# A change to a kernel

A Trainium2 kernel in Tile for eight cores. Each change is traced through the code before it is run; then its result is given, and at the end why.

## The inputs

From the reference program:

~~~python
kernel_name = 'mk_prb_d1_jaxref_r4_3993e7'
~~~

The reference program's inputs, by name, type and shape, before any split over the cores:

~~~text
L0_attn_x: bfloat16 [4, 1024, 256]
L0_attn_W_in: bfloat16 [1024, 256]
L0_attn_conv_w: bfloat16 [512, 1, 4]
L0_attn_conv_b: bfloat16 [512]
L0_attn_W_x: bfloat16 [32, 512]
L0_attn_B_log: bfloat16 [512, 16]
L0_attn_W_out: bfloat16 [256, 512]
L0_attn_ln_g: bfloat16 [256]
L0_attn_ln_b: bfloat16 [256]
L0_ffn_weight: bfloat16 [256, 256]
L0_ffn_bias: bfloat16 [256]
~~~

## The kernel

This version passes the check below.

~~~python
import numpy as np
import ml_dtypes
import concourse.bass as bass
from concourse import mybir
from concourse.libnrt import PhysicalAddress, logical_to_physical_core_id
from concourse.kernels.custom_comms.operand import get_peer_info
F32 = mybir.dt.float32
BF = mybir.dt.bfloat16
F16 = mybir.dt.float16
I16 = mybir.dt.int16
A = mybir.AluOpType
AF = mybir.ActivationFunctionType
X = mybir.AxisListType.X
ET = mybir.EngineType
P = 128
D = 256
DI = 512
NT = 4
TOK = 512
DECAY = 0.95
EPS = 1e-5
GROUPS = [list(range(8))]
def input_shard_spec():
    return {"L0_attn_x": (("core_a", "core_b"), None, None)}
def _consts():
    p = np.arange(P)[:, None].astype(np.float64)
    t = np.arange(P)[None, :].astype(np.float64)
    lt = np.where(t >= p, DECAY ** np.maximum(t - p, 0), 0.0)
    wcs = np.zeros((P, NT, 32))
    for s in range(NT):
        for i in range(NT):
            end = TOK - 1 if i == 0 else P * i - 1
            age = end - (P * s + np.arange(P))
            wcs[:, s, i] = np.where(age >= 0, DECAY ** np.maximum(age, 0).astype(np.float64), 0.0)
    sel = np.zeros((P, TOK))
    for j in range(4):
        for i in range(1, NT):
            sel[32 * j + i, P * i : P * (i + 1)] = DECAY ** (np.arange(P) + 1.0)
    big = np.concatenate([lt, wcs.reshape(P, -1), sel], axis=1)
    dec = np.zeros((2, 4, TOK))
    dec[1] = DECAY ** (np.arange(TOK) + 1.0)
    return big.astype(ml_dtypes.bfloat16), dec.astype(ml_dtypes.bfloat16)
def _peer(arm, rank):
    node_logical = arm.logical - arm.logical % 8 + rank
    pa = PhysicalAddress.from_phys(
        logical_to_physical_core_id(node_logical, arm.node_id_4), node_id=arm.node_id_4
    )
    return get_peer_info(arm.pa, pa)
def kernel(tc, ins, outs):
    nc = tc.nc
    v, g, a, pe, sp = nc.vector, nc.gpsimd, nc.scalar, nc.tensor, nc.sync
    out = outs[0]
    big_np, dec_np = _consts()
    big_d = nc.inline_tensor(big_np, "cbig")
    dec_d = nc.inline_tensor(dec_np, "cdec")
    zero_d = nc.inline_tensor(np.zeros((3, D), ml_dtypes.bfloat16), "czero")
    xin_d = ins["L0_attn_x"]
    with tc.sbuf_pool(name="sb", bufs=1) as sb, tc.psum_pool(name="ps", bufs=1) as ps:
        def unit():
            return ps.tile([P, 2, 512], F32, name="unit", tag="unit", bufs=2)
        def mm():
            return ps.tile([P, 512], F32, name="mm", tag="mm", bufs=2)
        def tr(dt=BF):
            return ps.tile([P, 1024 if dt == BF else 512], dt, name="tr", tag="tr", bufs=2)
        def t_(shape, dt, name, bufs=1):
            return sb.tile(shape, dt, name=name, bufs=bufs)
        gather = [t_([P, 8, D], BF, f"gather{i}") for i in range(NT)]
        CI = t_([P, P], BF, "CI")
        with tc.collective(replica_groups=GROUPS, shared_outs=[*(t[:] for t in gather), CI[:]], sems=5) as cc, tc.manual_schedule(
            engines={ET.PE, ET.Activation, ET.DVE, ET.Pool, ET.SP}
        ):
            csem, gsems = cc.sems[0], cc.sems[1:]
            x_sb = t_([P, NT, D], BF, "x_sb")
            xh = t_([3, D], BF, "xh")
            dec = t_([P, TOK], BF, "dec")
            blog = t_([P, 4, 16], BF, "blog")
            w_in = t_([P, 8, D], BF, "w_in")
            w_in_d = ins["L0_attn_W_in"].rearrange("(n p) d -> p n d", p=P)
            for arm in tc.SwitchCoreId([ET.SP], n=128):
                half = arm.logical % 2
                src = xin_d[0, half * TOK : half * TOK + TOK, :].rearrange("(n p) d -> p n d", p=P)
                sp.dma_start(out=x_sb[:, 0:2, :], in_=src[:, 0:2, :])
                sp.dma_start(out=blog[:], in_=ins["L0_attn_B_log"].rearrange("(n p) s -> p n s", p=P))
                sp.dma_start(out=x_sb[:, 2:4, :], in_=src[:, 2:4, :])
                sp.dma_start(out=w_in[:, 0:4, :], in_=w_in_d[:, 0:4, :])
                sp.dma_start(out=xh[:], in_=xin_d[0, TOK - 3 : TOK, :] if half else zero_d[:, :])
            w_x = t_([16, DI], BF, "w_x")
            sp.dma_start(out=w_x[:], in_=ins["L0_attn_W_x"][16:32, :])
            w_o = t_([P, 2, DI], BF, "w_o")
            sp.dma_start(out=w_o[:], in_=ins["L0_attn_W_out"].rearrange("(n p) d -> p n d", p=P))
            cw = t_([P, 4, 4], BF, "cw")
            cb = t_([P, 4], BF, "cb")
            with nc.allow_non_contiguous_dma(reason="small"):
                sp.dma_start(out=cw[:], in_=ins["L0_attn_conv_w"].rearrange("(n p) o k -> p n (o k)", p=P))
            sp.dma_start(out=w_in[:, 4:8, :], in_=w_in_d[:, 4:8, :])
            big = t_([P, big_np.shape[1]], BF, "big")
            sp.dma_start(out=big[:], in_=big_d[:, :])
            LT = big[:, 0:P]
            WCS = big[:, P : 2 * P].rearrange("p (s i) -> p s i", s=NT)
            SEL = big[:, 2 * P :]
            wf = t_([P, 2, D], BF, "wf")
            sp.dma_start(out=wf[:], in_=ins["L0_ffn_weight"].rearrange("(n p) d -> p n d", p=P))
            with nc.allow_non_contiguous_dma(reason="small"):
                sp.dma_start(out=cb[:], in_=ins["L0_attn_conv_b"].rearrange("(n p) -> p n", p=P))
            brow = t_([2, D], BF, "brow")
            sp.dma_start(out=brow[0:1, :], in_=ins["L0_ffn_bias"][:].rearrange("(o d) -> o d", o=1))
            sp.dma_start(out=brow[1:2, :], in_=ins["L0_attn_ln_b"][:].rearrange("(o d) -> o d", o=1))
            g_bc = t_([P, D], BF, "g_bc")
            sp.dma_start(
                out=g_bc[:],
                in_=ins["L0_attn_ln_g"][:].rearrange("(o d) -> o d", o=1).broadcast_to([P, D]),
            )
            for arm in tc.SwitchCoreId([ET.SP], n=128):
                sp.dma_start(out=dec[0:P:32, :], in_=dec_d[arm.logical % 2, :, :])
            a.preload_act_table(AF.Exp)
            warm = t_([P, 512], BF, "warm")
            v.memset(warm[:], 0.0)
            mhalf = t_([P, 4], F32, "mhalf")
            v.memset(mhalf[:], -0.5)
            mv = t_([P, 5, 2], F32, "mv")
            v.memset(mv[:, 4, :], 1.0)
            epsb = t_([P, 1], F32, "epsb")
            v.memset(epsb[:], EPS)
            w_xT = t_([P, 4, 32], BF, "w_xT")
            v.memset(w_xT[:], 0.0)
            bexp = t_([P, 4, 4, 32], BF, "bexp")
            v.memset(bexp[:], 0.0)
            ones2 = t_([2, P], BF, "ones2")
            v.memset(ones2[:], 1.0)
            one_sq = t_([P, P], BF, "one_sq")
            v.memset(one_sq[:], 1.0)
            ident_t = t_([P, P], BF, "ident")
            ident = ident_t[:]
            g.affine_select(
                ident, one_sq[:], pattern=[[-1, P]], compare_op=A.is_equal, fill=0.0, base=0, channel_multiplier=1
            )
            mean_t = t_([P, 2, D], BF, "mean_t")
            v.memset(mean_t[:], -1.0 / D)
            cen = t_([P, 2, D], BF, "cen")
            g.affine_select(
                cen[:],
                mean_t[:],
                pattern=[[P, 2], [-1, D]],
                compare_op=A.not_equal,
                fill=1.0 - 1.0 / D,
                base=0,
                channel_multiplier=1,
            )
            pw = mm()
            for _ in range(7):
                pe.matmul(pw[:], lhsT=warm[:, 0:P], rhs=warm[:], start=True, stop=True)
            a.activation(bexp[:, :, :, 0:16], blog[:].unsqueeze(2).to_broadcast([P, 4, 4, 16]), AF.Exp)
            a.preload_act_table(AF.Silu)
            bT = t_([P, 4, P], BF, "bT")
            pt = tr()
            for j in range(4):
                pe.transpose(pt[:, j * P : (j + 1) * P], bexp[:, j].rearrange("p c n -> p (c n)"), ident)
            a.copy(bT[:], pt[:, 0:512].rearrange("p (j c) -> p j c", j=4))
            ve = t_([P, 5], F32, "ve")
            rstd = t_([P, 5], F32, "rstd")
            nmr = t_([P, 5], F32, "nmr")
            xn = t_([P, NT, D], BF, "xn")
            xnh = t_([3, D], BF, "xnh")
            st = t_([P, 5, 6], F32, "st")
            def rsqrt(lo, hi):
                v.tensor_scalar(ve[:, lo:hi], mv[:, lo:hi, 1], EPS, None, A.add)
                g.tensor_tensor(rstd[:, lo:hi], ve[:, lo:hi], mhalf[:, 0 : hi - lo], A.pow)
            def norm(i):
                v.tensor_scalar(xn[:, i, :], x_sb[:, i, :], mv[:, i, 0:1], rstd[:, i : i + 1], A.subtract, A.mult)
            def shift(lo, hi):
                v.scalar_tensor_tensor(nmr[:, lo:hi], mv[:, lo:hi, 0], -1.0, rstd[:, lo:hi], A.mult, A.mult)
            xn32 = t_([P, NT, D], F32, "xn32")
            def fp32(i):
                a.activation(xn32[:, i, :], x_sb[:, i, :], AF.Identity, scale=rstd[:, i : i + 1], bias=nmr[:, i : i + 1])
            for i in (0, 1):
                v.bn_stats(st[:, i, :], x_sb[:, i, :])
            for i in (0, 1):
                v.bn_aggr(mv[:, i, :], st[:, i, :])
            rsqrt(0, 2)
            for i in (2, 3):
                v.bn_stats(st[:, i, :], x_sb[:, i, :])
            for i in (2, 3):
                v.bn_aggr(mv[:, i, :], st[:, i, :])
            norm(0)
            rsqrt(2, 4)
            norm(1)
            shift(0, 2)
            v.bn_stats(st[0:3, 4, :], xh[:])
            w_inT = t_([P, 2, 2 * DI], BF, "w_inT")
            def w_in_transpose(h):
                pt = tr()
                for j in range(4):
                    for k in range(2):
                        pe.transpose(
                            pt[:, k * DI + j * P : k * DI + (j + 1) * P], w_in[:, h * 4 + j, k * P : (k + 1) * P], ident
                        )
                return pt[:].rearrange("p (k e) -> p k e", k=2)
            wv = w_in_transpose(0)
            a.copy(w_inT[:, :, 0:256], wv[:, :, 0:256])
            a.copy(w_inT[:, :, 256:512], wv[:, :, 256:512])
            xnT = t_([P, 2, 3 + TOK], BF, "xnT")
            def xn_transpose(h):
                pt = tr()
                for ii in range(2):
                    for k in range(2):
                        pe.transpose(
                            pt[:, k * 256 + ii * P : k * 256 + (ii + 1) * P], xn[:, 2 * h + ii, k * P : (k + 1) * P], ident
                        )
                return pt, pt[:, 0:512].rearrange("p (k t) -> p k t", k=2)
            w_oT = t_([P, 4, D], BF, "w_oT")
            uo = unit()
            uov = uo[:].rearrange("p b (j o) -> p (b j) o", j=2)
            def w_out(j):
                for k in range(2):
                    pe.matmul(
                        uov[:, j, :], lhsT=w_o[:, k, j * P : (j + 1) * P], rhs=cen[:, k, :], start=k == 0, stop=k == 1
                    )
            diag = t_([P, 4, 4, P], BF, "diag")
            cbf = t_([P, 4], F32, "cbf")
            def taps(j):
                g.affine_select(
                    diag[:, j],
                    cw[:, j].unsqueeze(2).to_broadcast([P, 4, P]),
                    pattern=[[0, 4], [-1, P]],
                    compare_op=A.is_equal,
                    fill=0.0,
                    base=0,
                    channel_multiplier=1,
                )
            taps(0)
            pt, xv = xn_transpose(0)
            for j in range(4):
                pe.transpose(pt[:, 512 + j * 16 : 512 + (j + 1) * 16], w_x[:, j * P : (j + 1) * P], ident[0:16, 0:16])
            v.tensor_copy(xnT[:, :, 3:259], xv)
            norm(2)
            norm(3)
            shift(2, 4)
            v.bn_aggr(mv[0:3, 4, :], st[0:3, 4, :])
            v.tensor_copy(w_xT[:, :, 0:16], pt[:, 512:576].rearrange("p (j n) -> p j n", j=4))
            rsqrt(4, 5)
            w_out(0)
            w_out(1)
            fp32(0)
            taps(1)
            g.tensor_copy(cbf[:], cb[:])
            taps(2)
            taps(3)
            class Quant:
                def __init__(self, src, n, nm):
                    self.src, self.n = src, n
                    nb = n * 8
                    self.am = t_([P, nb], F32, nm + "am")
                    self.sc = t_([P, nb], F32, nm + "sc")
                    self.rs = t_([P, nb], F32, nm + "rs")
                    self.u = t_([P, nb, 32], F16, nm + "u")
                    self.m = t_([P, nb, 32], F16, nm + "m")
                    self.m2 = t_([P, nb, 32], F16, nm + "m2")
                    self.t = t_([P, nb, 32], BF, nm + "t")
                    self.q = t_([P, nb, 32], BF, nm + "q")
                    self.xd = t_([P, nb, 32], BF, nm + "xd")
                    self.d = self.xd[:].rearrange("p (n b) c -> p n (b c)", n=n)
                def scale(self, h):
                    b = slice(h * 16, h * 16 + 16)
                    s = self.src[:, h * 2 : h * 2 + 2, :].rearrange("p n (b c) -> p (n b) c", c=32)
                    yield v.tensor_reduce(self.am[:, b], s, X, A.max, apply_absolute_value=True)
                    yield v.tensor_scalar(self.sc[:, b], self.am[:, b], 1.0 / 7.5, 1e-30, A.mult, A.max)
                    yield v.reciprocal(self.rs[:, b], self.sc[:, b])
                    yield g.tensor_tensor(
                        self.u[:, b, :], s, self.rs[:, b].unsqueeze(2).to_broadcast([P, 16, 32]), A.mult
                    )
                def round(self, h):
                    b = slice(h * 16, h * 16 + 16)
                    u, m, m2, t, q = (z[:, b, :] for z in (self.u, self.m, self.m2, self.t, self.q))
                    yield v.tensor_scalar(m.bitcast(I16), u.bitcast(I16), 0x7C00, 0x0200, A.bitwise_and, A.bitwise_or)
                    yield v.tensor_scalar(m2, m, 1.5, 16.0, A.max, A.mult)
                    yield v.tensor_tensor(t, u, m2, A.add)
                    yield v.tensor_tensor(q, t, m2, A.subtract)
                    yield g.tensor_tensor(
                        self.xd[:, b, :], q, self.sc[:, b].unsqueeze(2).to_broadcast([P, 16, 32]), A.mult
                    )
            def step(n, *gens):
                for _ in range(n):
                    for q in gens:
                        next(q)
            qw, qx = Quant(wf, 2, "w"), Quant(xn32, 4, "x")
            s0, sw, s1 = qx.scale(0), qw.scale(0), qx.scale(1)
            xi = t_([P, 4, 3 + TOK], BF, "xi")
            def x_inner(h, jp):
                u = mm()
                for jj in range(2):
                    j = 2 * jp + jj
                    for k in range(2):
                        pe.matmul(
                            u[:, jj * 256 : (jj + 1) * 256],
                            lhsT=w_inT[:, k, j * P : (j + 1) * P],
                            rhs=xnT[:, k, 3 + h * 256 : 3 + (h + 1) * 256],
                            start=k == 0,
                            stop=k == 1,
                        )
                o = xi[:, 2 * jp : 2 * jp + 2, 3 + h * 256 : 3 + (h + 1) * 256]
                return o, u[:].rearrange("p (j t) -> p j t", j=2)
            A01 = x_inner(0, 0)
            pt, xv = xn_transpose(1)
            A23 = x_inner(0, 1)
            v.tensor_copy(xnT[:, :, 259:515], xv)
            w_out(2)
            v.tensor_scalar(xnh[:], xh[:], mv[0:3, 4, 0:1], rstd[0:3, 4:5], A.subtract, A.mult)
            step(1, sw)
            a.copy(*A01)
            a.copy(*A23)
            B01 = x_inner(1, 0)
            for k in range(2):
                pe.transpose(pt[:, 512 + k * 4 : 512 + k * 4 + 3], xnh[:, k * P : (k + 1) * P], ident[0:3, 0:3])
            w_out(3)
            fp32(1)
            v.tensor_copy(xnT[:, :, 0:3], pt[:, 512:520].rearrange("p (k t) -> p k t", k=2)[:, :, 0:3])
            B23 = x_inner(1, 1)
            ph = tr(F32)
            for j in range(4):
                for k in range(2):
                    pe.matmul(
                        ph[:, j * 4 : j * 4 + 3],
                        lhsT=w_inT[:, k, j * P : (j + 1) * P],
                        rhs=xnT[:, k, 0:3],
                        start=k == 0,
                        stop=k == 1,
                    )
            wvz = w_in_transpose(1)
            v.tensor_copy(*B01)
            v.tensor_copy(xi[:, :, 0:3], ph[:, 0:16].rearrange("p (j t) -> p j t", j=4)[:, :, 0:3])
            step(2, sw)
            a.copy(*B23)
            fp32(2)
            a.copy(w_inT[:, :, DI : 2 * DI], wvz)
            fp32(3)
            step(1, sw)
            step(1, s0, s1)
            step(3, s0, s1)
            sz = t_([P, 4, TOK], BF, "sz")
            def z_pair(h):
                u = unit()
                for jj in range(2):
                    j = 2 * h + jj
                    for k in range(2):
                        pe.matmul(
                            u[:, jj, :],
                            lhsT=w_inT[:, k, DI + j * P : DI + (j + 1) * P],
                            rhs=xnT[:, k, 3:],
                            start=k == 0,
                            stop=k == 1,
                        )
                a.activation(sz[:, 2 * h : 2 * h + 2, :], u[:], AF.Silu)
            XT = t_([P, 4, TOK], BF, "XT")
            Xt = t_([P, NT, DI], BF, "Xt")
            def conv(j):
                u = mm()
                for k in range(4):
                    pe.matmul(u[:], lhsT=diag[:, j, k, :], rhs=xi[:, j, k : k + TOK], start=k == 0, stop=k == 3)
                a.activation(XT[:, j, :], u[:], AF.Silu, bias=cbf[:, j : j + 1])
            def to_tokens(j):
                pt = tr()
                for i in range(NT):
                    pe.transpose(pt[:, i * P : (i + 1) * P], XT[:, j, i * P : (i + 1) * P], ident)
                v.tensor_copy(Xt[:, :, j * P : (j + 1) * P], pt[:, 0:512].rearrange("p (i c) -> p i c", i=NT))
            conv(0)
            conv(1)
            z_pair(0)
            a.copy(w_oT[:], uov[:])
            to_tokens(0)
            conv(2)
            r0, rw, r1 = qx.round(0), qw.round(0), qx.round(1)
            step(2, rw, r0)
            to_tokens(1)
            step(3, rw, r0)
            conv(3)
            step(2, r1)
            to_tokens(2)
            step(3, r1)
            uz = unit()
            def z_one(jj):
                for k in range(2):
                    pe.matmul(
                        uz[:, jj, :],
                        lhsT=w_inT[:, k, DI + (2 + jj) * P : DI + (3 + jj) * P],
                        rhs=xnT[:, k, 3:],
                        start=k == 0,
                        stop=k == 1,
                    )
            z_one(0)
            to_tokens(3)
            z_one(1)
            a.activation(sz[:, 2:4, :], uz[:], AF.Silu)
            wdT = t_([P, 2, D], BF, "wdT")
            xdT = t_([P, 2, TOK], BF, "xdT")
            fx = t_([P, NT, D], BF, "fx")
            def xd_transpose(h):
                hs = slice(h * 256, (h + 1) * 256)
                pt = tr()
                for ii in range(2):
                    for k in range(2):
                        pe.transpose(
                            pt[:, k * 256 + ii * P : k * 256 + (ii + 1) * P],
                            qx.d[:, 2 * h + ii, k * P : (k + 1) * P],
                            ident,
                        )
                a.copy(xdT[:, :, hs], pt[:, 0:512].rearrange("p (k t) -> p k t", k=2))
            def ffn(h):
                u = mm()
                for ii in range(2):
                    i = 2 * h + ii
                    o = u[:, ii * D : (ii + 1) * D]
                    pe.matmul(o, lhsT=ident, rhs=x_sb[:, i, :], start=True, stop=False)
                    pe.matmul(o, lhsT=ones2[:], rhs=brow[:], start=False, stop=False)
                    for k in range(2):
                        pe.matmul(o, lhsT=xdT[:, k, i * P : (i + 1) * P], rhs=wdT[:, k, :], start=False, stop=k == 1)
                return fx[:, 2 * h : 2 * h + 2, :], u[:].rearrange("p (i o) -> p i o", i=2)
            pS = tr(F32)
            for s in range(NT):
                for j in range(4):
                    pe.matmul(
                        pS[32 * j : 32 * j + 32, 0:P],
                        lhsT=WCS[:, s, :],
                        rhs=Xt[:, s, j * P : (j + 1) * P],
                        start=s == 0,
                        stop=s == NT - 1,
                        tile_position=(0, 32 * j),
                    )
            Sev = t_([P, P], BF, "Sev")
            v.tensor_copy(Sev[:], pS[:, 0:P])
            for arm in tc.SwitchCoreId([ET.Pool], n=256):
                to = _peer(arm, (arm.logical % 8) ^ 1)
                cc.remote_dma(
                    CI[:],
                    Sev[:],
                    remote_sem=csem,
                    pid=to.peer_pid,
                    routing_id=to.peer_routing_id,
                    dma_engine_mask=to.peer_dma_mask,
                )
            cc.wait_inc(csem, 16, acquire=[CI[:]])
            pC = tr(F32)
            for j in range(4):
                for c in range(4):
                    pe.matmul(
                        pC[32 * c : 32 * c + 32, 0:P],
                        lhsT=w_xT[:, j, :],
                        rhs=XT[:, j, c * P : (c + 1) * P],
                        start=j == 0,
                        stop=j == 3,
                        tile_position=(0, 32 * c),
                    )
            pt = tr()
            for k in range(2):
                for n in range(2):
                    pe.transpose(pt[:, k * D + n * P : k * D + (n + 1) * P], qw.d[:, n, k * P : (k + 1) * P], ident)
            a.copy(wdT[:], pt[:, 0:512].rearrange("p (k o) -> p k o", k=2))
            xd_transpose(0)
            sCT = t_([P, P], BF, "sCT")
            v.tensor_copy(sCT[:], pC[:, 0:P])
            G = t_([P, 4, TOK], BF, "G")
            uy = [mm(), mm(), tr(F32), tr(F32)]
            for j in range(4):
                for c in range(4):
                    pe.matmul(
                        uy[c][:, j * P : (j + 1) * P],
                        lhsT=bT[32 * c : 32 * c + 16, j, :],
                        rhs=sCT[32 * c : 32 * c + 16, :],
                        start=True,
                        stop=True,
                        tile_position=(32 * c, 0),
                    )
            yb = t_([P, 2, 4, P], BF, "yb")
            for c in range(2):
                a.copy(yb[:, c], uy[c + 2][:].rearrange("p (j t) -> p j t", j=4))
            def cb_gate(c):
                cs = slice(c * P, (c + 1) * P)
                yc = uy[c][:].rearrange("p (j t) -> p j t", j=4) if c < 2 else yb[:, c - 2]
                v.tensor_tensor(G[:, :, cs], yc, sz[:, :, cs], A.mult)
            for c in range(4):
                cb_gate(c)
            a.preload_act_table(AF.Sqrt)
            uh = [unit(), unit()]
            def enter(lhsT, rhs, n, first):
                for j in range(4):
                    q = slice(32 * j, 32 * j + n)
                    pe.matmul(
                        uh[j // 2][:, j % 2, :],
                        lhsT=lhsT[q, :],
                        rhs=rhs[q, :],
                        start=first,
                        stop=not first,
                        tile_position=(32 * j, 0),
                    )
            enter(Sev, SEL, 4, True)
            for j in range(4):
                for i in range(NT):
                    pe.matmul(
                        uh[j // 2][:, j % 2, i * P : (i + 1) * P],
                        lhsT=Xt[:, i, j * P : (j + 1) * P],
                        rhs=LT,
                        start=False,
                        stop=False,
                    )
            enter(CI, dec, 1, False)
            f0 = ffn(0)
            xd_transpose(1)
            a.copy(*f0)
            y = t_([P, 4, TOK], BF, "y")
            res = t_([P, NT, D], BF, "res")
            ssq = t_([P, NT], F32, "ssq")
            sd = t_([P, NT], F32, "sd")
            rs2 = t_([P, NT], F32, "rs2")
            outv = out.rearrange("b (h i p) d -> i p (b h) d", h=2, i=NT, p=P)
            def gate(c):
                cs = slice(c * P, (c + 1) * P)
                for jp in range(2):
                    v.tensor_tensor(
                        y[:, 2 * jp : 2 * jp + 2, cs], uh[jp][:, :, cs], G[:, 2 * jp : 2 * jp + 2, cs], A.mult
                    )
            po = {}
            def project(i):
                po[i] = (tr(F32) if i < 2 else mm())[:, 0:D]
                pe.matmul(po[i], lhsT=ident, rhs=xn[:, i, :], start=True, stop=False)
                for j in range(4):
                    pe.matmul(po[i], lhsT=y[:, j, i * P : (i + 1) * P], rhs=w_oT[:, j, :], start=False, stop=j == 3)
            def var2(i):
                junk = t_([P, D], BF, "junk", 2)
                one = slice(i, i + 1)
                a.activation(junk[:], po[i], AF.Square, scale=1.0 / 16.0, accum_out=ssq[:, one])
                a.activation(sd[:, one], ssq[:, one], AF.Sqrt, bias=epsb[:])
                v.reciprocal(rs2[:, one], sd[:, one])
            def norm2(i):
                t1 = t_([P, D], BF, "t1", 2)
                t2 = t_([P, D], BF, "t2", 2)
                a.activation(t1[:], po[i], AF.Identity, scale=rs2[:, i : i + 1])
                v.tensor_tensor(t2[:], t1[:], g_bc[:], A.mult)
                v.tensor_tensor(res[:, i, :], t2[:], fx[:, i, :], A.add)
            def send(i):
                for arm in tc.SwitchCoreId([ET.Pool, ET.SP], n=256):
                    rank = arm.logical % 8
                    if rank == 0:
                        cc.wait_inc(gsems[i], 8 * 4 + 16 * 3, acquire=[gather[i][:]])
                        sp.dma_start(out=outv[i][:, 0, :], in_=res[:, i, :])
                        sp.dma_start(out=outv[i][:, 1:8, :], in_=gather[i][:, 1:8, :])
                    else:
                        to = _peer(arm, 0)
                        cc.remote_dma(
                            gather[i][:, rank, :],
                            res[:, i, :],
                            remote_sem=gsems[i],
                            pid=to.peer_pid,
                            routing_id=to.peer_routing_id,
                            dma_engine_mask=to.peer_dma_mask,
                        )
            gate(0)
            project(0)
            gate(1)
            f1 = ffn(1)
            var2(0)
            gate(2)
            project(1)
            norm2(0)
            send(0)
            a.copy(*f1)
            project(2)
            var2(1)
            gate(3)
            project(3)
            for i in range(1, NT):
                norm2(i)
                send(i)
                if i < 3:
                    var2(i + 1)
~~~

## The check

Each version is built for the chip and then run in the instruction-level simulator with its race detector on. The run must end, and the outputs must be finite and agree with the reference within bounds. A version can fail by a data race, a semaphore race, a deadlock, NaN or inf, wrong values, a read of memory that it has not written, or a refusal by the build. The simulator fills memory that was never written with NaN and refuses most reads of bytes that still belong to an earlier tile. Tile gives a tile its slot at its first write; tiles of one tag take their slots in the order in which the code first writes them, while other ready work may be reordered; a deadlock over slots is found when the kernel is built.

## Change 1, to the kernel above

~~~diff
--- before.py
+++ after.py
@@ -56,8 +56,10 @@
     zero_d = nc.inline_tensor(np.zeros((3, D), ml_dtypes.bfloat16), "czero")
     xin_d = ins["L0_attn_x"]
     with tc.sbuf_pool(name="sb", bufs=1) as sb, tc.psum_pool(name="ps", bufs=1) as ps:
-        def unit():
-            return ps.tile([P, 2, 512], F32, name="unit", tag="unit", bufs=2)
+        def ba():
+            return ps.tile([P, 512], F32, name="ba", tag="ba", bufs=2)
+        def bb():
+            return ps.tile([P, 512], F32, name="bb", tag="bb", bufs=2)
         def mm():
             return ps.tile([P, 512], F32, name="mm", tag="mm", bufs=2)
         def tr(dt=BF):
@@ -170,7 +172,10 @@
             def shift(lo, hi):
                 v.scalar_tensor_tensor(nmr[:, lo:hi], mv[:, lo:hi, 0], -1.0, rstd[:, lo:hi], A.mult, A.mult)
             xn32 = t_([P, NT, D], F32, "xn32")
-            def fp32(i):
+            def fp32(i, pool=False):
+                if pool:
+                    g.tensor_scalar(xn32[:, i, :], x_sb[:, i, :], mv[:, i, 0:1], rstd[:, i : i + 1], A.subtract, A.mult)
+                    return
                 a.activation(xn32[:, i, :], x_sb[:, i, :], AF.Identity, scale=rstd[:, i : i + 1], bias=nmr[:, i : i + 1])
             for i in (0, 1):
                 v.bn_stats(st[:, i, :], x_sb[:, i, :])
@@ -186,6 +191,8 @@
             norm(1)
             shift(0, 2)
             v.bn_stats(st[0:3, 4, :], xh[:])
+            v.bn_aggr(mv[0:3, 4, :], st[0:3, 4, :])
+            rsqrt(4, 5)
             w_inT = t_([P, 2, 2 * DI], BF, "w_inT")
             def w_in_transpose(h):
                 pt = tr()
@@ -207,13 +214,14 @@
                             pt[:, k * 256 + ii * P : k * 256 + (ii + 1) * P], xn[:, 2 * h + ii, k * P : (k + 1) * P], ident
                         )
                 return pt, pt[:, 0:512].rearrange("p (k t) -> p k t", k=2)
+            def w_out_evac(h):
+                a.copy(w_oT[:, 2 * h : 2 * h + 2, :], uo[h][:].rearrange("p (j o) -> p j o", j=2))
             w_oT = t_([P, 4, D], BF, "w_oT")
-            uo = unit()
-            uov = uo[:].rearrange("p b (j o) -> p (b j) o", j=2)
+            uo = [ba(), ba()]
             def w_out(j):
                 for k in range(2):
                     pe.matmul(
-                        uov[:, j, :], lhsT=w_o[:, k, j * P : (j + 1) * P], rhs=cen[:, k, :], start=k == 0, stop=k == 1
+                        uo[j // 2][:, (j % 2) * D : (j % 2 + 1) * D], lhsT=w_o[:, k, j * P : (j + 1) * P], rhs=cen[:, k, :], start=k == 0, stop=k == 1
                     )
             diag = t_([P, 4, 4, P], BF, "diag")
             cbf = t_([P, 4], F32, "cbf")
@@ -234,10 +242,9 @@
             v.tensor_copy(xnT[:, :, 3:259], xv)
             norm(2)
             norm(3)
+            v.tensor_scalar(xnh[:], xh[:], mv[0:3, 4, 0:1], rstd[0:3, 4:5], A.subtract, A.mult)
             shift(2, 4)
-            v.bn_aggr(mv[0:3, 4, :], st[0:3, 4, :])
             v.tensor_copy(w_xT[:, :, 0:16], pt[:, 512:576].rearrange("p (j n) -> p j n", j=4))
-            rsqrt(4, 5)
             w_out(0)
             w_out(1)
             fp32(0)
@@ -285,8 +292,7 @@
             qw, qx = Quant(wf, 2, "w"), Quant(xn32, 4, "x")
             s0, sw, s1 = qx.scale(0), qw.scale(0), qx.scale(1)
             xi = t_([P, 4, 3 + TOK], BF, "xi")
-            def x_inner(h, jp):
-                u = mm()
+            def x_inner(h, jp, u):
                 for jj in range(2):
                     j = 2 * jp + jj
                     for k in range(2):
@@ -299,22 +305,19 @@
                         )
                 o = xi[:, 2 * jp : 2 * jp + 2, 3 + h * 256 : 3 + (h + 1) * 256]
                 return o, u[:].rearrange("p (j t) -> p j t", j=2)
-            A01 = x_inner(0, 0)
+            A01 = x_inner(0, 0, mm())
             pt, xv = xn_transpose(1)
-            A23 = x_inner(0, 1)
+            A23 = x_inner(0, 1, mm())
             v.tensor_copy(xnT[:, :, 259:515], xv)
             w_out(2)
-            v.tensor_scalar(xnh[:], xh[:], mv[0:3, 4, 0:1], rstd[0:3, 4:5], A.subtract, A.mult)
+            a.copy(*A01)
+            pt = tr()
+            for k in range(2):
+                pe.transpose(pt[:, k * 4 : k * 4 + 3], xnh[:, k * P : (k + 1) * P], ident[0:3, 0:3])
+            v.tensor_copy(xnT[:, :, 0:3], pt[:, 0:8].rearrange("p (k t) -> p k t", k=2)[:, :, 0:3])
             step(1, sw)
-            a.copy(*A01)
             a.copy(*A23)
-            B01 = x_inner(1, 0)
-            for k in range(2):
-                pe.transpose(pt[:, 512 + k * 4 : 512 + k * 4 + 3], xnh[:, k * P : (k + 1) * P], ident[0:3, 0:3])
-            w_out(3)
-            fp32(1)
-            v.tensor_copy(xnT[:, :, 0:3], pt[:, 512:520].rearrange("p (k t) -> p k t", k=2)[:, :, 0:3])
-            B23 = x_inner(1, 1)
+            B01 = x_inner(1, 0, bb())
             ph = tr(F32)
             for j in range(4):
                 for k in range(2):
@@ -325,31 +328,31 @@
                         start=k == 0,
                         stop=k == 1,
                     )
-            wvz = w_in_transpose(1)
-            v.tensor_copy(*B01)
+            B23 = x_inner(1, 1, bb())
+            w_out(3)
+            a.copy(*B01)
             v.tensor_copy(xi[:, :, 0:3], ph[:, 0:16].rearrange("p (j t) -> p j t", j=4)[:, :, 0:3])
             step(2, sw)
-            a.copy(*B23)
+            v.tensor_copy(*B23)
+            fp32(1)
             fp32(2)
-            a.copy(w_inT[:, :, DI : 2 * DI], wvz)
-            fp32(3)
+            fp32(3, pool=True)
             step(1, sw)
-            step(1, s0, s1)
-            step(3, s0, s1)
+            step(1, s0)
+            step(1, s1)
+            step(3, s0)
+            w_out_evac(0)
             sz = t_([P, 4, TOK], BF, "sz")
-            def z_pair(h):
-                u = unit()
-                for jj in range(2):
-                    j = 2 * h + jj
-                    for k in range(2):
-                        pe.matmul(
-                            u[:, jj, :],
-                            lhsT=w_inT[:, k, DI + j * P : DI + (j + 1) * P],
-                            rhs=xnT[:, k, 3:],
-                            start=k == 0,
-                            stop=k == 1,
-                        )
-                a.activation(sz[:, 2 * h : 2 * h + 2, :], u[:], AF.Silu)
+            def z(j, u):
+                for k in range(2):
+                    pe.matmul(
+                        u[:],
+                        lhsT=w_inT[:, k, DI + j * P : DI + (j + 1) * P],
+                        rhs=xnT[:, k, 3:],
+                        start=k == 0,
+                        stop=k == 1,
+                    )
+                a.activation(sz[:, j, :], u[:], AF.Silu)
             XT = t_([P, 4, TOK], BF, "XT")
             Xt = t_([P, NT, DI], BF, "Xt")
             def conv(j):
@@ -362,48 +365,45 @@
                 for i in range(NT):
                     pe.transpose(pt[:, i * P : (i + 1) * P], XT[:, j, i * P : (i + 1) * P], ident)
                 v.tensor_copy(Xt[:, :, j * P : (j + 1) * P], pt[:, 0:512].rearrange("p (i c) -> p i c", i=NT))
+            r0, rw, r1 = qx.round(0), qw.round(0), qx.round(1)
             conv(0)
+            wvz = w_in_transpose(1)
+            a.copy(w_inT[:, :, DI : 2 * DI], wvz)
             conv(1)
-            z_pair(0)
-            a.copy(w_oT[:], uov[:])
+            step(1, rw, s1)
+            step(1, rw, s1)
+            step(1, s1)
             to_tokens(0)
             conv(2)
-            r0, rw, r1 = qx.round(0), qw.round(0), qx.round(1)
-            step(2, rw, r0)
+            step(2, rw)
             to_tokens(1)
-            step(3, rw, r0)
+            step(4, r0)
+            w_out_evac(1)
             conv(3)
-            step(2, r1)
+            step(1, rw)
+            step(1, r0)
+            z(0, bb())
             to_tokens(2)
-            step(3, r1)
-            uz = unit()
-            def z_one(jj):
-                for k in range(2):
-                    pe.matmul(
-                        uz[:, jj, :],
-                        lhsT=w_inT[:, k, DI + (2 + jj) * P : DI + (3 + jj) * P],
-                        rhs=xnT[:, k, 3:],
-                        start=k == 0,
-                        stop=k == 1,
-                    )
-            z_one(0)
             to_tokens(3)
-            z_one(1)
-            a.activation(sz[:, 2:4, :], uz[:], AF.Silu)
+            step(5, r1)
+            z(1, bb())
             wdT = t_([P, 2, D], BF, "wdT")
             xdT = t_([P, 2, TOK], BF, "xdT")
             fx = t_([P, NT, D], BF, "fx")
-            def xd_transpose(h):
-                hs = slice(h * 256, (h + 1) * 256)
+            def xd_transpose():
                 pt = tr()
-                for ii in range(2):
+                for i in range(NT):
                     for k in range(2):
                         pe.transpose(
-                            pt[:, k * 256 + ii * P : k * 256 + (ii + 1) * P],
-                            qx.d[:, 2 * h + ii, k * P : (k + 1) * P],
-                            ident,
+                            pt[:, k * TOK + i * P : k * TOK + (i + 1) * P], qx.d[:, i, k * P : (k + 1) * P], ident
                         )
-                a.copy(xdT[:, :, hs], pt[:, 0:512].rearrange("p (k t) -> p k t", k=2))
+                a.copy(xdT[:], pt[:].rearrange("p (k t) -> p k t", k=2))
+            def wd_transpose():
+                pt = tr()
+                for k in range(2):
+                    for n in range(2):
+                        pe.transpose(pt[:, k * D + n * P : k * D + (n + 1) * P], qw.d[:, n, k * P : (k + 1) * P], ident)
+                a.copy(wdT[:], pt[:, 0:512].rearrange("p (k o) -> p k o", k=2))
             def ffn(h):
                 u = mm()
                 for ii in range(2):
@@ -438,6 +438,7 @@
                     dma_engine_mask=to.peer_dma_mask,
                 )
             cc.wait_inc(csem, 16, acquire=[CI[:]])
+            z(2, ba())
             pC = tr(F32)
             for j in range(4):
                 for c in range(4):
@@ -449,15 +450,10 @@
                         stop=j == 3,
                         tile_position=(0, 32 * c),
                     )
-            pt = tr()
-            for k in range(2):
-                for n in range(2):
-                    pe.transpose(pt[:, k * D + n * P : k * D + (n + 1) * P], qw.d[:, n, k * P : (k + 1) * P], ident)
-            a.copy(wdT[:], pt[:, 0:512].rearrange("p (k o) -> p k o", k=2))
-            xd_transpose(0)
+            z(3, ba())
             sCT = t_([P, P], BF, "sCT")
             v.tensor_copy(sCT[:], pC[:, 0:P])
-            G = t_([P, 4, TOK], BF, "G")
+            G = t_([P, 4, 4, P], BF, "G")
             uy = [mm(), mm(), tr(F32), tr(F32)]
             for j in range(4):
                 for c in range(4):
@@ -473,56 +469,61 @@
             for c in range(2):
                 a.copy(yb[:, c], uy[c + 2][:].rearrange("p (j t) -> p j t", j=4))
             def cb_gate(c):
-                cs = slice(c * P, (c + 1) * P)
                 yc = uy[c][:].rearrange("p (j t) -> p j t", j=4) if c < 2 else yb[:, c - 2]
-                v.tensor_tensor(G[:, :, cs], yc, sz[:, :, cs], A.mult)
+                e = v if c < 3 else g
+                e.tensor_tensor(G[:, c], yc, sz[:, :, c * P : (c + 1) * P], A.mult)
+            cb_gate(0)
+            cb_gate(1)
+            cb_gate(3)
+            uh = [bb(), bb(), ba(), ba()]
             for c in range(4):
-                cb_gate(c)
-            a.preload_act_table(AF.Sqrt)
-            uh = [unit(), unit()]
-            def enter(lhsT, rhs, n, first):
+                q = slice(32 * c, 32 * c + 1)
+                pe.matmul(
+                    uh[c][:], lhsT=warm[q, 0:P], rhs=warm[q, :], start=True, stop=False, tile_position=(32 * c, 0)
+                )
+            def enter(lhsT, rhs, n, last):
+                for r in range(4):
+                    for j in range(4):
+                        c = (j + r) % 4
+                        if c == 0 and not last:
+                            continue
+                        q = slice(32 * j, 32 * j + n)
+                        pe.matmul(
+                            uh[c][:, j * P : (j + 1) * P],
+                            lhsT=lhsT[q, :],
+                            rhs=rhs[q, c * P : (c + 1) * P],
+                            start=False,
+                            stop=last,
+                            tile_position=(32 * j, 0),
+                        )
+            enter(Sev, SEL, 4, False)
+            for c in range(NT):
                 for j in range(4):
-                    q = slice(32 * j, 32 * j + n)
-                    pe.matmul(
-                        uh[j // 2][:, j % 2, :],
-                        lhsT=lhsT[q, :],
-                        rhs=rhs[q, :],
-                        start=first,
-                        stop=not first,
-                        tile_position=(32 * j, 0),
-                    )
-            enter(Sev, SEL, 4, True)
-            for j in range(4):
-                for i in range(NT):
-                    pe.matmul(
-                        uh[j // 2][:, j % 2, i * P : (i + 1) * P],
-                        lhsT=Xt[:, i, j * P : (j + 1) * P],
+                    pe.matmul(
+                        uh[c][:, j * P : (j + 1) * P],
+                        lhsT=Xt[:, c, j * P : (j + 1) * P],
                         rhs=LT,
                         start=False,
                         stop=False,
                     )
-            enter(CI, dec, 1, False)
-            f0 = ffn(0)
-            xd_transpose(1)
-            a.copy(*f0)
-            y = t_([P, 4, TOK], BF, "y")
+            wd_transpose()
+            xd_transpose()
+            enter(CI, dec, 1, True)
+            a.preload_act_table(AF.Sqrt)
+            y = t_([P, NT, 4, P], BF, "y")
             res = t_([P, NT, D], BF, "res")
             ssq = t_([P, NT], F32, "ssq")
             sd = t_([P, NT], F32, "sd")
             rs2 = t_([P, NT], F32, "rs2")
             outv = out.rearrange("b (h i p) d -> i p (b h) d", h=2, i=NT, p=P)
             def gate(c):
-                cs = slice(c * P, (c + 1) * P)
-                for jp in range(2):
-                    v.tensor_tensor(
-                        y[:, 2 * jp : 2 * jp + 2, cs], uh[jp][:, :, cs], G[:, 2 * jp : 2 * jp + 2, cs], A.mult
-                    )
+                v.tensor_tensor(y[:, c], uh[c][:].rearrange("p (j t) -> p j t", j=4), G[:, c], A.mult)
             po = {}
             def project(i):
-                po[i] = (tr(F32) if i < 2 else mm())[:, 0:D]
+                po[i] = (bb() if i < 2 else ba())[:, 0:D]
                 pe.matmul(po[i], lhsT=ident, rhs=xn[:, i, :], start=True, stop=False)
                 for j in range(4):
-                    pe.matmul(po[i], lhsT=y[:, j, i * P : (i + 1) * P], rhs=w_oT[:, j, :], start=False, stop=j == 3)
+                    pe.matmul(po[i], lhsT=y[:, i, j], rhs=w_oT[:, j, :], start=False, stop=j == 3)
             def var2(i):
                 junk = t_([P, D], BF, "junk", 2)
                 one = slice(i, i + 1)
@@ -530,10 +531,8 @@
                 a.activation(sd[:, one], ssq[:, one], AF.Sqrt, bias=epsb[:])
                 v.reciprocal(rs2[:, one], sd[:, one])
             def norm2(i):
-                t1 = t_([P, D], BF, "t1", 2)
                 t2 = t_([P, D], BF, "t2", 2)
-                a.activation(t1[:], po[i], AF.Identity, scale=rs2[:, i : i + 1])
-                v.tensor_tensor(t2[:], t1[:], g_bc[:], A.mult)
+                v.scalar_tensor_tensor(t2[:], po[i], rs2[:, i : i + 1], g_bc[:], A.mult, A.mult)
                 v.tensor_tensor(res[:, i, :], t2[:], fx[:, i, :], A.add)
             def send(i):
                 for arm in tc.SwitchCoreId([ET.Pool, ET.SP], n=256):
@@ -554,16 +553,19 @@
                         )
             gate(0)
             project(0)
+            cb_gate(2)
+            f0 = ffn(0)
             gate(1)
-            f1 = ffn(1)
             var2(0)
+            project(1)
+            a.copy(*f0)
             gate(2)
-            project(1)
             norm2(0)
             send(0)
+            f1 = ffn(1)
+            var2(1)
+            project(2)
             a.copy(*f1)
-            project(2)
-            var2(1)
             gate(3)
             project(3)
             for i in range(1, NT):
~~~

### Trace

1. Hunks, in order.
 - `unit` (2 slots of 2 banks) becomes `ba` and `bb`, each 2 slots of 1 bank.
 - `fp32` gains a Pool form.
 - `bn_aggr` and `rsqrt(4, 5)` for the halo move up; the `xnh` write moves up.
 - `uo` becomes two `ba` tiles, with `w_out_evac(h)`.
 - `x_inner` takes its tile as an argument; B01 and B23 use `bb`. The `xnh` transposes get their own `tr` tile.
 - `z(j, u)` replaces `z_pair`/`z_one`. The quantiser steps are redistributed.
 - `xd_transpose` does all four tiles; `wd_transpose` is new and moves later.
 - `G` and `y` become [P, 4, 4, P], chunk first. `cb_gate(3)` goes to Pool.
 - `uh` becomes four one-bank tiles by token chunk, opened by zero matmuls. `enter` rotates row tiles over banks.
 - `project` uses `bb`/`ba`; `norm2` is fused; the tail is reordered.

2. PSUM space: ba 2 + bb 2 + mm 2 + tr 2 = 8 banks, exactly the eight present. [P, 512] F32 is 2 KiB, one bank.

3. Slots of `bb`, under the program order that `manual_schedule` fixes: B01, B23, z0, z1, uh0, uh1, po0, po1. z0 needs B01 freed: `a.copy(*B01)` stands earlier. z1 needs `v.tensor_copy(*B23)`, also earlier. uh0 and uh1 need the two Silu reads. po0 needs uh0, read last by `gate(0)`, printed before `project(0)`; po1 needs `gate(1)`, printed before `project(1)`. No cycle.

4. Slots of `ba`: uo0, uo1, z2, z3, uh2, uh3, po2, po3. `w_out_evac(0)` and `w_out_evac(1)` both precede `z(2, ba())`. uh2 and uh3 follow the Silu reads. `gate(2)` precedes `project(2)`, and `gate(3)` precedes `project(3)`.

5. Slots of `mm`: pw, A01, A23, conv 0 to 3, uy0, uy1, f0, f1. f0 takes uy0's slot, freed by `cb_gate(0)`; f1 takes uy1's, freed by `cb_gate(1)`. Both gates come before the `uh` block, so neither ffn blocks PE.

6. Slots of `tr`: is the new halo tile safe? It needs the slot of `xn_transpose(0)`, whose readers are the `xnT[:, :, 3:259]` copy and the `w_xT` copy, both earlier on DVE. `ph` needs `xn_transpose(1)`, read by the 259:515 copy before it. wvz takes the halo tile's slot, read by the `xnT[:, :, 0:3]` copy. Later, uy2 and uy3 follow pS and pC, freed by the Sev and sCT copies. The wd and xd tiles follow the two `yb` copies. All readers precede.

7. Halo values: `bn_stats(st[0:3, 4, :], xh[:])` is directly followed by `bn_aggr`, then `rsqrt(4, 5)`, then `xnh` after `norm(3)`. `mv[:, 4, :]` was set to 1.0, so ve[3:128, 4] is defined. The transposes write three bf16 columns at 0 and at 4. The Trainium skill's PSUM page says a 2-byte transpose pads an odd last slot with zero; that is column 3 or 7, and only `[:, :, 0:3]` is read.

8. Does `w_out(3)` destroy `w_out(2)`? Both share uo[1] with `start=True`. `start` clears bits and not data, and group 2 is finished, so its columns 0:256 stand.

9. Quantiser counts. sw: 1 + 2 + 1 = 4 of 4. s0: 1 + 3 = 4. s1: 1 + 1 + 1 + 1 = 4. rw: 1 + 1 + 2 + 1 = 5. r0: 4 + 1 = 5. r1: 5. No generator is exhausted and none is left short. Are inputs written first? s0 reads xn32 tiles 0 and 1, after `fp32(0)` and `fp32(1)`; s1 reads 2 and 3, after `fp32(2)` and `fp32(3, pool=True)`. r1 starts after s1's fourth step.

10. Pool legality: `g.tensor_scalar` reads bf16 x_sb and two fp32 [P, 1] scalars, all in SBUF. The formula (x − mean)·rstd equals the Act form. `cb_gate(3)` on Pool reads `yb[:, 1]`, the SBUF copy of uy[3], and sz; no PSUM. Should the exchange wait sit on Pool, the remote write precedes it on every core, so the peer's write still goes out.

11. z: `w_inT[:, :, DI:]` is written by `a.copy(..., wvz)` between conv 0 and conv 1, before `z(0, bb())`. The sz rows 0 to 3 are all written before `cb_gate(0)`.

12. The state block. `warm` is zero, so each `start=True` matmul over [P, 512] sets uh[c] to zero and its bits over the whole bank. Everything after uses `start=False`. First: Sev, r=0: (j1,c1), (j2,c2), (j3,c3). Skipping c=0 is right, as `sel` fills only `P * i` for i ≥ 1. r=1: (0,1), (1,2), (2,3). Last, r=3: (0,3), (2,1), (3,2). Then 16 LT products, Xt[:, c, j] into columns j*P, then CI with dec columns c*P, all 16 pairs, `stop=True`. The sum per (j, chunk c) equals the former one.

13. Row tiles and banks: can two row tiles meet in one bank? (j1,c1) writes uh[1] columns 128:256; three matmuls later (j0,c1) writes columns 0:128 of the same bank from row tile 0. The Trainium skill's PSUM page warns that different row tiles must not write one bank at once. Its TensorE page says different row tiles start about 4 ns apart, so the distance of three does not by itself close this on the chip. Both writes are on one queue, and MATMULs start and complete in program order; the columns are disjoint, so the values do not depend on overlap. The rotation keeps neighbouring matmuls in different banks. No printed line puts a wait there. This remains an open risk of B.

14. Chunk-first views: `gate(c)` reads uh[c] as [P, 4, 128], G[:, c] likewise, and writes y[:, c]. `project(i)` uses `y[:, i, j]`, the transposed meaning of the old `y[:, j, iP:]`. G[:, 2] is written by `cb_gate(2)` before `gate(2)`; its source yb[:, 0] was copied earlier. G[:, 3] comes from Pool before `gate(3)`.

15. FFN: `xd_transpose` fills k*512 + i*128, the whole 1024-column tile, copied to xdT in the same layout. wdT and xdT precede `ffn(0)`. fx 0 and 1 are copied before `norm2(0)`; fx 2 and 3 before `norm2(2)`.

16. Fused `norm2`: one PSUM tensor input, one SBUF tensor and an fp32 scalar; legal on DVE. `rs2` comes from `var2(i)` before each use. The `gsems` counts and sends are unchanged.

17. Weighing: slots, counts, layouts, operands and semaphores close. The riskiest new access is the rotated `enter` of step 13. Its values are settled by queue order and `uh[c][:, j * P : (j + 1) * P]`; bank overlap is closed only by the rotation, which is not a wait. A pass is forecast, with a bank conflict as the main alternative.

Verdict before the run: it passes the check (chance of passing: 60 in 100).

### Result

The version failed with a data race.

~~~text
concourse.bass_interp.WorkerRaceCondition: Worker process crashed during simulation: 1 (exit code 1), 2 (exit code 1), 3 (exit code 1), 4 (exit code 1), 5 (exit code 1), 6 (exit code 1), 7 (exit code 1), 8 (exit code 1)
Worker 1 raised bass_rust.PsumBankConflict: PSUM bank conflict (core 0): PE WRITE(bb_1517) and the earlier PE WRITE(bb_1517) both use PSUM bank 7, partitions 0-31, and nothing orders them: the earlier instruction is PE instruction #332 and engine PE is only synchronized with PE instructions through #290. PSUM collision: two Tensor Engine matmuls from different row tiles (stationary operands at SBUF partitions 32 and 0, tiling mode 32x128) write the same PSUM bank quadrant (partitions 0-127 and 0-127) without ordering. The PE array runs different row tiles of one tiling mode concurrently; on tr [cut]
Prior Instruction I-1524 :  PE Matmult out=[dt.float32@bb_1517_set+128:[[512, 128], [1, 128]]] in=[dt.bfloat16@big_764_set+24960:[[768, 4], [1, 128]], dt.bfloat16@Sev_1202_set+4096:[[128, 4], [1, 128]]] start_tensor_calc=False stop_tensor_calc=False tile_size=(32, 128) tile_position=(32, 0) ldweights=False  layer=timed_kernel
Current Instruction I-1527 :  PE Matmult out=[dt.float32@bb_1517_set:[[512, 128], [1, 128]]] in=[dt.bfloat16@big_764_set+384:[[768, 4], [1, 128]], dt.bfloat16@Sev_1202_set:[[128, 4], [1, 128]]] start_tensor_calc=False stop_tensor_calc=False tile_size=(32, 128) tile_position=(0, 0) ldweights=False  layer=timed_kernel
Prior Instruction Traceback:
File "kernel.py", line 499, in kernel
enter(Sev, SEL, 4, False)
File "kernel.py", line 491, in enter
pe.matmul(
F
~~~

## Trying a fix

Step 13 found this: I-1524 is (j1,c1), columns 128:256, and I-1527 is (j0,c1), columns 0:128, both in bb_1517, bank 7, with PE synchronized only through #290. `enter(CI, dec, 1, True)` repeats the slip. Block-masked full-height operands leave no row tiles in either call.

~~~diff
--- before.py
+++ after.py
@@ -33,12 +33,13 @@
             age = end - (P * s + np.arange(P))
             wcs[:, s, i] = np.where(age >= 0, DECAY ** np.maximum(age, 0).astype(np.float64), 0.0)
-    sel = np.zeros((P, TOK))
+    sel = np.zeros((P, NT, 4, P))
     for j in range(4):
         for i in range(1, NT):
-            sel[32 * j + i, P * i : P * (i + 1)] = DECAY ** (np.arange(P) + 1.0)
-    big = np.concatenate([lt, wcs.reshape(P, -1), sel], axis=1)
-    dec = np.zeros((2, 4, TOK))
-    dec[1] = DECAY ** (np.arange(TOK) + 1.0)
-    return big.astype(ml_dtypes.bfloat16), dec.astype(ml_dtypes.bfloat16)
+            sel[32 * j + i, i, j, :] = DECAY ** (np.arange(P) + 1.0)
+    big = np.concatenate([lt, wcs.reshape(P, -1), sel.reshape(P, -1)], axis=1)
+    dec = np.zeros((2, P, NT, 4, P))
+    for j in range(4):
+        dec[1, 32 * j, :, j, :] = (DECAY ** (np.arange(TOK) + 1.0)).reshape(NT, P)
+    return big.astype(ml_dtypes.bfloat16), dec.reshape(2, P, -1).astype(ml_dtypes.bfloat16)
 def _peer(arm, rank):
     node_logical = arm.logical - arm.logical % 8 + rank
@@ -75,5 +76,5 @@
             x_sb = t_([P, NT, D], BF, "x_sb")
             xh = t_([3, D], BF, "xh")
-            dec = t_([P, TOK], BF, "dec")
+            dec = t_([P, NT * TOK], BF, "dec")
             blog = t_([P, 4, 16], BF, "blog")
             w_in = t_([P, 8, D], BF, "w_in")
@@ -114,5 +115,5 @@
             )
             for arm in tc.SwitchCoreId([ET.SP], n=128):
-                sp.dma_start(out=dec[0:P:32, :], in_=dec_d[arm.logical % 2, :, :])
+                sp.dma_start(out=dec[:], in_=dec_d[arm.logical % 2, :, :])
             a.preload_act_table(AF.Exp)
             warm = t_([P, 512], BF, "warm")
@@ -482,20 +483,14 @@
                     uh[c][:], lhsT=warm[q, 0:P], rhs=warm[q, :], start=True, stop=False, tile_position=(32 * c, 0)
                 )
-            def enter(lhsT, rhs, n, last):
-                for r in range(4):
-                    for j in range(4):
-                        c = (j + r) % 4
-                        if c == 0 and not last:
-                            continue
-                        q = slice(32 * j, 32 * j + n)
-                        pe.matmul(
-                            uh[c][:, j * P : (j + 1) * P],
-                            lhsT=lhsT[q, :],
-                            rhs=rhs[q, c * P : (c + 1) * P],
-                            start=False,
-                            stop=last,
-                            tile_position=(32 * j, 0),
-                        )
-            enter(Sev, SEL, 4, False)
+            def enter(lhsT, rhs, last):
+                for c in range(0 if last else 1, NT):
+                    pe.matmul(
+                        uh[c][:],
+                        lhsT=lhsT[:],
+                        rhs=rhs[:, c * TOK : (c + 1) * TOK],
+                        start=False,
+                        stop=last,
+                    )
+            enter(Sev, SEL, False)
             for c in range(NT):
                 for j in range(4):
@@ -509,5 +504,5 @@
             wd_transpose()
             xd_transpose()
-            enter(CI, dec, 1, True)
+            enter(CI, dec, True)
             a.preload_act_table(AF.Sqrt)
             y = t_([P, NT, 4, P], BF, "y")
~~~

Each `uh` bank now sees one row-tiled opener and then full-height matmuls, a mode change the passing kernel also made. Row 32j+i feeds only column block j, so the sums stay; all rows of Sev and CI are written and finite. SEL and dec grow to 2048 columns each, 6 KiB more per partition together. A later fault hidden by this one is the main risk; a pass is likely. Chance of passing: 80 in 100.

The patched version passed the check.

The pass confirms that one full-height matmul per bank and call, 7 in place of 28 row-tiled ones, removes the conflict in both `enter` calls, and that the masked sums agree; the patched version was not run on a chip. This cures the fault and keeps the chunk-first banks. It gives up row-tile concurrency in `enter` and takes 6 KiB more per partition for constants. The `enter(CI, dec, True)` hunk was not run alone.

## Why change 1 failed

The deciding rule is in the Trainium skill's PSUM page: different row tiles may not write one bank at the same time, and software has to order them; queue order is not enough. Before the change `uh[j // 2][:, j % 2, :]` gave each row tile its own bank.

A chip would be exposed too: the same page reports error 1004, measured, for two row tiles in one bank × quadrant at 4 or more columns, and each of these matmuls writes 128. This pair's actual overlap on a chip is not run.

The trace in hindsight. Step 13 found the very pair and left it an open risk, but played it down with two arguments: "the columns are disjoint, so the values do not depend on overlap" and "MATMULs start and complete in program order". The second is true of the queue, but does not keep two row tiles from writing the bank at the same time, and the first is false where they do. The PSUM page says a collision goes by bank × quadrant, not by address, and reports errors or wrong sums for two row tiles. The step itself noted the 4 ns starts and that no printed line waits, which already gave the finding.

Step 17 then ranked the conflict as only the main alternative to a pass and called the rotation what closes it; rotation only spaces the writes. Recounting steps 9 and 12 confirms their numbers, and the check found no second fault in the patched version. The final `enter(CI, dec, 1, True)` had the same pattern, for instance row tiles 0 and 3 in `uh[0]`; no run reached it in that form, since the patched version replaces it as well.

To carry over. When a change regroups row-tiled matmuls (`tile_position=(32 * j, 0)`) over PSUM banks, list the row tiles of one tiling mode that write each bank × 32-partition quadrant: two different ones with nothing but the PE queue between them are a conflict, whatever the columns or the distance on the PE queue.
